# A change to a kernel

A Trainium2 kernel in raw Bass for eight cores. Each change is traced through the code before it is run; then its result is given, and at the end why.

## The inputs

From the reference program:

~~~python
kernel_name = 'mk_sandwich_d1_jaxref_2048_f36910'
def setup_inputs(seed: int = 0):
    np.random.seed(seed)
    _w = jnp.asarray
    def _L0_attn_setup():
        import jax, jax.numpy as jnp
        import numpy as np
        BATCH, SEQ, EMBED, STATE = (4, 2048, 2048, 16)
        key = jax.random.key(seed)
        ks = jax.random.split(key, 8)
        s = 0.02
        return {'x': jax.random.normal(ks[0], (BATCH, SEQ, EMBED), jnp.float32), 'proj_in_w': jax.random.normal(ks[1], (EMBED, EMBED), jnp.float32) * s, 'proj_in_b': jnp.zeros((EMBED,), jnp.float32), 'proj_out_w': jax.random.normal(ks[2], (EMBED, EMBED), jnp.float32) * s, 'proj_out_b': jnp.zeros((EMBED,), jnp.float32), 'A': jax.random.normal(ks[3], (EMBED, STATE), jnp.float32) * 0.01, 'B_w': jax.random.normal(ks[4], (STATE, EMBED), jnp.float32) * s, 'C_w': jax.random.normal(ks[5], (EMBED, STATE), jnp.float32) * s, 'D_param': jnp.ones((EMBED,), jnp.float32)}
    _L0_attn_in = _L0_attn_setup()
    def _L0_ffn_setup():
        import jax, jax.numpy as jnp
        import numpy as np
        HIDDEN = 2048
        INTER = 8192
        B, S = (4, 1024)
        def _qmatmul(x, w_int8, scale):
            y = jnp.einsum('bsh,ho->bso', x, w_int8.astype(x.dtype))
            return y * scale
        key = jax.random.key(seed)
        ks = jax.random.split(key, 7)
        x = jax.random.normal(ks[0], (B, S, HIDDEN), dtype=jnp.float32)
        w_gate = jax.random.randint(ks[1], (HIDDEN, INTER), -128, 128, dtype=jnp.int32).astype(jnp.int8)
        w_up = jax.random.randint(ks[2], (HIDDEN, INTER), -128, 128, dtype=jnp.int32).astype(jnp.int8)
        w_down = jax.random.randint(ks[3], (INTER, HIDDEN), -128, 128, dtype=jnp.int32).astype(jnp.int8)
        s_gate = jax.random.uniform(ks[4], (INTER,), dtype=jnp.float32) * 0.02 + 0.001
        s_up = jax.random.uniform(ks[5], (INTER,), dtype=jnp.float32) * 0.02 + 0.001
        s_down = jax.random.uniform(ks[6], (HIDDEN,), dtype=jnp.float32) * 0.02 + 0.001
        return {'x': x, 'w_gate': w_gate, 'w_up': w_up, 'w_down': w_down, 's_gate': s_gate, 's_up': s_up, 's_down': s_down}
    _L0_ffn_in = _L0_ffn_setup()
    _d = {
        "L0_attn_x": _L0_attn_in["x"],
        "L0_attn_proj_in_w": _L0_attn_in["proj_in_w"],
        "L0_attn_proj_in_b": _L0_attn_in["proj_in_b"],
        "L0_attn_proj_out_w": _L0_attn_in["proj_out_w"],
        "L0_attn_proj_out_b": _L0_attn_in["proj_out_b"],
        "L0_attn_A": _L0_attn_in["A"],
        "L0_attn_B_w": _L0_attn_in["B_w"],
        "L0_attn_C_w": _L0_attn_in["C_w"],
        "L0_attn_D_param": _L0_attn_in["D_param"],
        "L0_ffn_w_gate": _L0_ffn_in["w_gate"],
        "L0_ffn_w_up": _L0_ffn_in["w_up"],
        "L0_ffn_w_down": _L0_ffn_in["w_down"],
        "L0_ffn_s_gate": _L0_ffn_in["s_gate"],
        "L0_ffn_s_up": _L0_ffn_in["s_up"],
        "L0_ffn_s_down": _L0_ffn_in["s_down"],
    }
    _x0 = _d["L0_attn_x"]
    _d["L0_attn_x"] = jax.random.normal(jax.random.fold_in(jax.random.key(seed), 1), (4, 2048, 2048), dtype=_x0.dtype)
    del _x0
    return _d
~~~

## The kernel

This version passes the check below. Parts that the changes do not touch are left out, as marked.

~~~python
import contextlib
import numpy as np
import ml_dtypes
import concourse.bass as bass
import concourse.mybir as mybir
from concourse.bass_utils import run_bass_kernel_spmd
F32 = mybir.dt.float32
BF16 = mybir.dt.bfloat16
I8 = mybir.dt.int8
U8 = mybir.dt.uint8
AF = mybir.ActivationFunctionType
ALU = mybir.AluOpType
D = 2048
DT = 16
TOUT = 1024
PAD = 64
T = PAD + TOUT
# ... lines 18 to 20 left out
IT = 64
EPS = 1e-5
# ... lines 23 to 32 left out
N_BW, N_CW, N_WO, N_FF = DT, DT + 1, DT + 2, DT + 12
NF = 4
QP = IT // 2
OP = DT // 2
CH = 8
# ... lines 38 to 44 stand in the diff
    early += [(t, w) for t in (4, 5, 6) for w in (0, 1)]
    early += [(t, 2) for t in range(4)]
    late = [(t, w) for t in range(4, DT) for w in ((2,) if t < 7 else (0, 1, 2))]
    return early, late
# ... lines 49 to 61 left out
def seven_units():
    units = []
    for c in range(QP // CH):
        for q in range(CH * c + (1 if c else NF), CH * c + CH + 1):
            if q < QP:
                units += [("g", q, 0), ("u", q, 0)]
        if c < QP // CH - 1:
            units += [("d", c, o) for o in range(OP)]
    return units
SU = seven_units()
NU = len(SU)
# ... lines 73 to 79 stand in the diff
INP_BANK.update({g: (0, 1, 2, 3, 6, 7)[i % 6] for i, g in enumerate(LATE)})
PACK_CAST = {k: k - 2 for k in range(2, 8)} | {k: k - 3 for k in range(9, 15)}
RG = {g: i for i, g in enumerate(read_groups())}
OUT = {g[1:]: i for i, g in enumerate([g for g in read_groups() if g[0] == "out"])}
# ... lines 84 to 88 left out
def build_program():
    nc = bass.Bass("TRN2", target_bir_lowering=False)
    d_xp = nc.dram_tensor("xpad", [128, DT * PAD], F32, kind="ExternalInput").ap()
    d_x = nc.dram_tensor("xT", [128, DT * TOUT], F32, kind="ExternalInput").ap()
# ... lines 93 to 99 left out
    d_wgu = nc.dram_tensor("wgu_q", [QP, 2, 128, 4096], I8, kind="ExternalInput").ap()
    d_wd = nc.dram_tensor("wd_q", [QP // CH, OP, 128, 4096], I8, kind="ExternalInput").ap()
# ... lines 102 to 104 left out
    d_out = nc.dram_tensor("out_xT", [128, DT * TOUT], F32, kind="ExternalOutput").ap()
    d_y = nc.dram_tensor("y_part", [OP, 128, 2048], F32, kind="Internal").ap()
# ... lines 107 to 109 left out
    pb = [es.enter_context(nc.psum_tensor(f"pb{i}", [128, 512], F32))
          for i in range(8)]
    def sem(name):
        return es.enter_context(nc.semaphore(name))
# ... lines 114 to 119 left out
    def REG(name, off, part, cols, dtype):
        return nc.alloc_sbuf_tensor_at(name, [part, cols], dtype,
                                       offset=arena_base + off).ap()
    O_X = 0
    O_XN = 65536
    O_F = O_XN + 34816
    O_PK = O_F + 34816
    O_TMP = O_PK + 24576
    O_RING = O_F + 65536
    O_CON = O_RING + R * 4096
    O_M1 = O_CON + 1792
    O_S = O_M1 + 4096
    XT = REG("XT", O_X, 128, DT * TOUT, F32)
    XN = REG("XN", O_XN, 128, DT * T, BF16)
    XP = REG("XP", O_F, 128, DT * T, BF16)
# ... lines 135 to 137 left out
    COLS = REG("COLS", O_CON, 128, 192, F32)
    AVGB = REG("AVGB", O_CON + 768, 128, 128, BF16)
    AVGF = REG("AVGF", O_CON + 1024, 128, 128, F32)
    EO = REG("EO", O_CON + 1536, 128, 128, BF16)
    M1 = REG("M1", O_M1, 128, TOUT, F32)
    SGC, SUC = COLS[:, 0:64], COLS[:, 64:128]
    SDC, BOUTC = COLS[:, 128:144], COLS[:, 144:160]
    DCOL, BINC = COLS[:, 160:176], COLS[:, 176:192]
# ... lines 146 to 165 left out
    VAR = REG("VAR", O_TMP + 4096, 128, 512, F32)
    FUS = REG("FUS", O_X, 128, 9 * 7 * 512, BF16)
    XF = REG("XF", O_F, 128, 5 * 8 * 512, BF16)
# ... lines 169 to 175 stand in the diff
        ((O_M1, O_M1 + 2048, O_S), (O_S + 2048, O_S + 4096, O_S + 6144)))]
    NSG = REG("NSG", O_CON + 1536, 128, 64, F32)
    NSD = BINC
    YS = REG("YS", O_M1, 128, 512, F32)
    YQ = REG("YQ", O_M1 + 2048, 128, 512, F32)
# ... lines 181 to 186 stand in the diff
        return XT[:, j * TOUT + c0:j * TOUT + c1]
    def XNj(j, c0, c1):
        return XN[:, j * T + c0:j * T + c1]
    def XPj(j, c0, c1):
        return XP[:, j * T + c0:j * T + c1]
# ... lines 192 to 197 left out
    def FU(q, f):
        c0 = ((q % 9) * 7 + f - 1) * 512
        return FUS[:, c0:c0 + 512]
    def XFORM(f, p):
# ... lines 202 to 205 left out
        c0 = ((4, 1, 3, 7, 6).index(f) * 8 + p) * 512
        return XF[:, c0:c0 + 512]
    def FRAW(q, i):
        return FR[:, (2 * q + i) * 512:(2 * q + i + 1) * 512]
    def GAP(g):
        return XNF[:, 1088 * g + 288:1088 * g + 800]
    def GQ(q, k):
        return GAP(4 * (q % 2) + k)
    def YQD(o, k):
        return GAP(4 * ((o + 1) % 2) + k)
    def YE(w, t):
# ... lines 217 to 224 stand in the diff
        return RING[:, (n % R) * 2048:(n % R + 1) * 2048]
    xpad3 = XPAD.rearrange("p (j c) -> p j c", j=DT)
    xn3 = XN.rearrange("p (j c) -> p j c", j=DT)
# ... lines 228 to 237 stand in the diff
    sig3 = SIGA.rearrange("p (j s) -> p j s", j=DT)
    sig83 = SIG8.rearrange("p (j s) -> p j s", j=DT)
    pkf4 = [p.rearrange("p (j o s) -> p j o s", j=8, o=NO) for p in PKF]
    NPAD = PAD - A0
    xpad_in, a_in, const_in, out_st = sem("xpad_in"), sem("a_in"), sem("const_in"), sem("out_st")
    x_in = [[sem(f"x_in{w}_{q}") for q in range(4)] for w in range(3)]
    ring_in = [sem(f"ring_in{i}") for i in range(R)]
    wx_in = [sem(f"wx_in{i}") for i in range(6)]
    sig_exp, sig_vec = sem("sig_exp"), sem("sig_vec")
    l1_cast, l1_sq, l1_stat = sem("l1_cast"), sem("l1_sq"), sem("l1_stat")
    l1_mean, l1_act, l1_var = sem("l1_mean"), sem("l1_act"), sem("l1_var")
    l1_pad, l1_sub, xn_vec = sem("l1_pad"), sem("l1_sub"), sem("xn_vec")
    inp_mm, xp_act = sem("inp_mm"), sem("xp_act")
    pow_done, pack_act = sem("pow_done"), sem("pack_act")
    z_mm, sp_act, dr_vec = sem("z_mm"), sem("sp_act"), sem("dr_vec")
    grp_mm, grp_out = sem("grp_mm"), sem("grp_out")
    tap_done, ss_mm, ss_act = sem("tap_done"), sem("ss_mm"), sem("ss_act")
    sq_act, st_mm = sem("sq_act"), sem("st_mm")
    ch_mean, ch_act, ch_var = sem("ch_mean"), sem("ch_act"), sem("ch_var")
    nrm_sub, nrm_mul, nrm_add = sem("nrm_sub"), sem("nrm_mul"), sem("nrm_add")
    q2_act, q2_mm, x2_sub, x2n_vec = sem("q2_act"), sem("q2_mm"), sem("x2_sub"), sem("x2n_vec")
    x1_st = sem("x1_st")
    neg_vec = sem("neg_vec")
    fl_mm, fl_gate, fl_fuse, fl_copy = sem("fl_mm"), sem("fl_gate"), sem("fl_fuse"), sem("fl_copy")
    xf_vec, fl_form = sem("xf_vec"), sem("fl_form")
    a_mm, b_mm, c_mm, d_mm = sem("a_mm"), sem("b_mm"), sem("c_mm"), sem("d_mm")
    n2_act, n23_act, s1_act, silu_act = sem("n2_act"), sem("n23_act"), sem("s1_act"), sem("silu_act")
    wsum_vec = sem("wsum_vec")
    c21_vec, d_vec, c12_vec = sem("c21_vec"), sem("d_vec"), sem("c12_vec")
    c11_vec, c22_vec = sem("c11_vec"), sem("c22_vec")
# ... lines 268 to 274 stand in the diff
        e.wait_ge(ring_in[n % R], 16 * (n // R + 1))
    def act_table(e, set_name):
        from concourse.hw_specs import get_activation_tables
        sid = list(get_activation_tables(nc.m.arch).keys()).index(set_name)
# ... lines 279 to 286 left out
    def wout_wait(e, t):
        if t < 8:
            ring_wait(e, N_WO + t)
        elif t < 14:
            e.wait_ge(wx_in[t - 8], 16)
        else:
            ring_wait(e, N_WO + t - 6)
    def sync_program(e):
        e.dma_start(out=XPAD, in_=d_xp).then_inc(xpad_in, 16)
        for w, (m0, m1) in enumerate(MAINW):
            if w == 1:
                ring_wait(e, 0)
            if w == 2:
                ring_wait(e, 2)
# ... lines 301 to 303 left out
        for w in range(2):
            for j0 in range(0, DT, 2):
                e.wait_ge(nrm_add, 16 * w + j0 + 2)
                e.dma_start(out=o_dr[:, j0:j0 + 2, 512 * w:512 * w + 512],
                            in_=x_sb[:, j0:j0 + 2, 512 * w:512 * w + 512]).then_inc(x1_st, 16)
        def part_in(c, o):
            s = (o + 1) % 2
            q = CH * c + 7 + o % 2
            e.wait_ge(y_st[s], 16 * (4 * c + o // 2))
            e.wait_ge(fuse_vec, 4 * (q - NF + 1))
            e.dma_start(out=gaps[:, 4 * s:4 * s + 4, 288:800], in_=y_dr[o]).then_inc(y_ld[s], 16)
        def part_out(c, o):
            s = (o + 1) % 2
            if c == 0:
                e.wait_ge(c22_vec, UI[("d", c, o)] + 1)
                e.wait_ge(c11_vec, UI[("d", c, o)] + 1)
                e.wait_ge(c12_vec, UI[("d", c, o)] + 1)
                e.wait_ge(c21_vec, UI[("d", c, o)] + 1)
            else:
                e.wait_ge(yadd_vec, 4 * (OP * (c - 1) + o + 1))
            e.dma_start(out=y_dr[o], in_=gaps[:, 4 * s:4 * s + 4, 288:800]).then_inc(y_st[s], 16)
        for c in range(QP // CH - 1):
            if c > 0:
                part_in(c, 0)
                part_in(c, 1)
            for o in range(OP):
# ... lines 330 to 337 stand in the diff
                e.wait_ge(y_st[1], 16 * 12)
                e.wait_ge(fuse_vec, 4 * (QP - 1 - NF))
# ... lines 340 to 352 stand in the diff
        def ring_load(n):
            dst = RT(n)[0:16, :] if n == N_CW else RT(n)
            e.dma_start(out=dst, in_=ring_src[n]).then_inc(ring_in[n % R], 16)
# ... lines 356 to 373 left out
        for t in list(range(8)) + [14, 15]:
            e.wait_ge(grp_mm, RG[("out", 1, t)] + 1)
            ring_load(N_WO + (t if t < 8 else t - 6) + R)
# ... lines 377 to 397 stand in the diff
            e.dma_start(out=dst, in_=src).then_inc(const_in, 16)
        act_table(e, "natural_log_exp_and_others")
        e.wait_ge(a_in, 16)
        e.activation(out=SIG8, in_=SIGA, func=AF.Exp, scale=-1.0).then_inc(sig_exp, 1)
        def ln1_squares(w):
            a1 = AW[w][1]
            m0, m1 = MAINW[w]
            if w == 0:
                e.wait_ge(xpad_in, 16)
                e.activation(out=xq3[:, :, A0:PAD], in_=xpad3[:, :, A0:PAD],
                             func=AF.Square).then_inc(l1_sq, 1)
            for j in range(DT):
                if j % 4 == 0:
                    e.wait_ge(x_in[w][j // 4], 16)
                e.activation(out=XPj(j, m0 + PAD, a1), in_=Xj(j, m0, m1),
                             func=AF.Square).then_inc(l1_sq, 1)
        def ln1_rstd(w):
# ... lines 415 to 419 left out
            e.activation(out=L1V[:, 0:n], in_=pb[bs][:, 0:n], func=AF.Square).then_inc(l1_act, 1)
            e.copy(out=M1[:, m0:m1], in_=pb[bs][:, m0 + PAD - a0:n]).then_inc(l1_mean, 1)
            e.wait_ge(l1_var, w + 1)
            e.activation(out=L1V[:, 0:n], in_=L1V[:, 0:n], func=AF.Ln).then_inc(l1_act, 1)
            e.wait_ge(l1_act, 3 * w + 2)
            e.activation(out=L1I[:, 0:n], in_=L1V[:, 0:n], func=AF.Exp, scale=-0.5).then_inc(l1_act, 1)
        def xp_evict(t, w):
            a0, a1 = AW[w]
            e.wait_ge(inp_mm, INP[(t, w)] + 1)
            e.activation(out=XPj(t, a0, a1), in_=pb[INP_BANK[(t, w)]][:, 0:a1 - a0],
                         func=AF.Identity, bias=BINC[:, t:t + 1]).then_inc(xp_act, 1)
# ... lines 431 to 449 left out
        for k, (t, w) in enumerate(LATE):
            xp_evict(t, w)
            if k + 1 in PACK_CAST:
                h, g = divmod(PACK_CAST[k + 1], NG)
                e.wait_ge(pow_done, pow_vec(g, h))
                e.copy(out=PK[:, (g * DT + 8 * h) * 128:(g * DT + 8 * h + 8) * 128],
                       in_=PKF[g % 2]).then_inc(pack_act, 1)
        for w, (a0, a1) in enumerate(AW):
# ... lines 458 to 464 left out
            e.activation(out=SPT[:, 0:n], in_=SPT[:, 0:n], func=AF.Exp, scale=-1.0).then_inc(sp_act, 1)
            e.wait_ge(sp_act, 3 * w + 2)
            e.activation(out=SPT[:, 0:n], in_=SPT[:, 0:n], func=AF.Ln, bias=1.0).then_inc(sp_act, 1)
        def state_copy(w):
            e.wait_ge(ss_mm, w + 1)
            e.copy(out=SST[w], in_=pb[6 + w][0:16, 0:512]).then_inc(ss_act, 1)
        def out_square(w, t):
# ... lines 472 to 475 left out
            e.activation(out=SQ[(n + 1) % 2], in_=YW(w, t), func=AF.Square).then_inc(sq_act, 1)
        def rstd(c, bs, mean_ap):
            if bs is not None:
                e.copy(out=MB, in_=pb[bs][:, 0:512]).then_inc(ch_mean, 1)
            e.activation(out=VAR, in_=mean_ap, func=AF.Square).then_inc(ch_act, 1)
            e.wait_ge(ch_var, c + 1)
            e.activation(out=VAR, in_=VAR, func=AF.Ln).then_inc(ch_act, 1)
            e.wait_ge(ch_act, 3 * c + 2)
            e.activation(out=INV, in_=VAR, func=AF.Exp, scale=-0.5).then_inc(ch_act, 1)
        def x1_square(w, j):
            k = 16 * w + j
            e.wait_ge(nrm_add, k + 1)
            if k >= 2:
                e.wait_ge(q2_mm, k - 1)
            e.activation(out=SQ[2 + j % 2], in_=XW(w, j), func=AF.Square).then_inc(q2_act, 1)
# ... lines 491 to 497 left out
        for t in range(2, DT):
            if t < 10:
                x1_square(0, 2 * t - 4)
            if t == 10:
                e.wait_ge(q2_mm, 16)
                e.wait_ge(nrm_add, 16)
# ... lines 504 to 510 left out
        def fill_gate(h, q, i):
# ... lines 512 to 516 left out
            e.activation(out=GF[i], in_=pb[i][:, 0:512], func=AF.Silu,
                         scale=(SGC if h else NSG)[:, col:col + 1]).then_inc(fl_gate, 1)
# ... lines 519 to 539 left out
        e.wait_ge(nrm_add, 32)
# ... lines 541 to 544 left out
        e.wait_ge(x1_st, 256)
        for q in range(NF):
# ... lines 547 to 550 left out
            e.copy(out=FU(q, 2), in_=FRAW(q, 0)).then_inc(fl_copy, 1)
        def free_unit(u):
            kind, x, o = SU[u]
            if kind == "g":
                e.wait_ge(c12_vec, u + 1)
                e.wait_ge(c22_vec, u + 1)
                e.wait_ge(c11_vec, u + 1)
            elif kind == "u":
                e.wait_ge(fuse_vec, 4 * (x - NF + 1))
            elif x == 0:
                e.wait_ge(c12_vec, u + 1)
                e.wait_ge(c22_vec, u + 1)
                e.wait_ge(c11_vec, u + 1)
            else:
                e.wait_ge(yadd_vec, 4 * (OP * (x - 1) + o + 1))
        def silu(u, k):
            q = SU[u][1]
            e.wait_ge((c11_vec, c12_vec, c21_vec, c22_vec)[k], u + 1)
# ... lines 569 to 571 left out
            e.activation(out=GQ(q, k), in_=GQ(q, k), func=AF.Silu,
                         scale=(SGC if k % 2 else NSG)[:, col:col + 1]).then_inc(silu_act, 1)
        for u, (kind, x, o) in enumerate(SU):
# ... lines 575 to 581 left out
            e.copy(out=n2, in_=pb[UB[u % 3]][:, 0:512]).then_inc(n2_act, 1)
            e.wait_ge(b_mm, u + 1)
            e.copy(out=s1, in_=pb[PBK[u % 2]][:, 0:512]).then_inc(s1_act, 1)
# ... lines 585 to 587 left out
            e.wait_ge(c_mm, u + 1)
            e.copy(out=n23, in_=pb[UB[u % 3]][:, 0:512]).then_inc(n23_act, 1)
            if u > 0 and SU[u - 1][0] == "g":
# ... lines 591 to 620 stand in the diff
        e.wait_ge(sig_vec, 1)
        e.reciprocal(out=SIGA, in_=SIG8).then_inc(sig_vec, 1)
        e.wait_ge(sig_vec, 2)
# ... lines 624 to 637 left out
        def ln1_apply(w):
# ... lines 639 to 644 left out
            e.scalar_tensor_tensor(out=L1V[:, 0:n], in0=pb[bq][:, 0:n], scalar=EPS,
                                   in1=L1V[:, 0:n], op0=ALU.add,
# ... lines 647 to 657 left out
            for j0 in range(0, DT, 2):
                for j in (j0, j0 + 1):
# ... lines 660 to 663 left out
                if j0 == 0:
                    e.wait_ge(l1_act, 3 * w + 3)
                for j in (j0, j0 + 1):
# ... lines 667 to 693 left out
        for w, (a0, a1) in enumerate(AW):
            n = a1 - a0
            e.wait_ge(sp_act, 3 * w + 3)
            e.scalar_tensor_tensor(out=DR[:, a0:a1], in0=pb[ZB[w]][:, 0:n], scalar=0.0,
                                   in1=SPT[:, 0:n], op0=ALU.max, op1=ALU.add).then_inc(dr_vec, 1)
# ... lines 699 to 723 left out
        def y_state(w, t):
            i = RG[("y", w, t)]
            c0 = PAD + 512 * w
            e.wait_ge(grp_mm, i + 1)
            e.scalar_tensor_tensor(out=XPj(t, c0, c0 + 512), in0=XPj(t, c0, c0 + 512),
                                   scalar=DCOL[:, t:t + 1], in1=pb[i % 4][:, 0:512],
                                   op0=ALU.mult, op1=ALU.add).then_inc(grp_out, 1)
        def out_evict(w, t):
            i = RG[("out", w, t)]
            e.wait_ge(grp_mm, i + 1)
            e.scalar_tensor_tensor(out=YW(w, t), in0=pb[i % 4][:, 0:512], scalar=BOUTC[:, t:t + 1],
                                   in1=YW(w, t), op0=ALU.add, op1=ALU.add).then_inc(grp_out, 1)
        def variance(c, bq):
            e.wait_ge(ch_act, 3 * c + 1)
            e.scalar_tensor_tensor(out=VAR, in0=pb[bq][:, 0:512], scalar=EPS, in1=VAR,
                                   op0=ALU.add, op1=ALU.subtract).then_inc(ch_var, 1)
        def norm_head(w, j0, c):
            e.wait_ge(ch_act, 3 * c + 3)
            for j in (j0, j0 + 1):
                k = 16 * w + j
                if k >= 2:
                    e.wait_ge(nrm_mul, k - 1)
                if j < 2 and w > 0:
                    e.wait_ge(x2n_vec, 16)
                e.tensor_sub(out=T1[j % 2], in0=YW(w, j), in1=MB).then_inc(nrm_sub, 1)
            for j in (j0, j0 + 1):
                k = 16 * w + j
                e.wait_ge(nrm_sub, k + 1)
                if k >= 2:
                    e.wait_ge(nrm_add, k - 1)
                e.tensor_mul(out=T2[j % 2], in0=T1[j % 2], in1=INV).then_inc(nrm_mul, 1)
        def norm_add(w, j):
            e.wait_ge(nrm_mul, 16 * w + j + 1)
            e.tensor_add(out=XW(w, j), in0=XW(w, j), in1=T2[j % 2]).then_inc(nrm_add, 1)
# ... lines 758 to 833 left out
        for j0 in range(0, 8, 2):
            x2n_pair(1, j0, 3)
        fill_first(3)
        for j0 in range(8, DT, 2):
# ... lines 838 to 869 left out
        def forms(q, r11, r12, r21, r22, done):
# ... lines 871 to 874 left out
            e.tensor_sub(out=FU(q, 7), in0=r21, in1=r22).then_inc(done, 1)
        e.wait_ge(x1_st, 256)
# ... lines 877 to 894 left out
        def gate_free(q):
            if q > CH:
                c = (q - 1) // CH - 1
                e.wait_ge(y_st[q % 2], 16 * (4 * c + (4 if q - 1 > CH * (c + 1) or q % 2 else 0)))
# ... lines 899 to 930 left out
        def c11(u):
# ... lines 932 to 941 left out
            else:
                e.wait_ge(yadd_vec, 4 * (OP * (x - 1) + o) + 1)
                e.wait_ge(c12_vec, u + 1)
            e.wait_ge(d_mm, u + 1)
            e.wait_ge(s1_act, u + 1)
            e.tensor_sub(out=dst, in0=pb[VB[u % 3]][:, 0:512], in1=s1).then_inc(c11_vec, 1)
        def c22(u):
# ... lines 949 to 953 left out
            elif kind == "d" and x == 0:
                dst = YQD(o, 3)
            else:
                e.wait_ge(c11_vec, u + 1)
            e.tensor_add(out=dst, in0=pb[UB[u % 3]][:, 0:512], in1=s1).then_inc(c22_vec, 1)
        def fuse(u, k):
# ... lines 960 to 963 left out
            last = q >= QP - CH
            dst = (FU(q, 2), FU(q, 3) if last else BT[q % 2][:, 0:512],
                   FU(q, 4) if last else BT[q % 2][:, 512:1024], FU(q, 5))[k]
            e.wait_ge((c11_vec, c12_vec, c21_vec, c22_vec)[k], u + 1)
            e.wait_ge(silu_act, n + (3, 2, 1, 4)[k])
            if k in (1, 2) and not last and q - NF >= 2:
                e.wait_ge(form_vec, 5 * (q - NF - 1))
            e.scalar_tensor_tensor(out=dst, in0=src, scalar=SUC[:, col:col + 1], in1=GQ(q, k),
                                   op0=ALU.mult, op1=ALU.mult).then_inc(fuse_vec, 1)
        def y_add(u, k):
# ... lines 974 to 976 left out
            e.wait_ge((c11_vec, c12_vec, c21_vec, c22_vec)[k], u + 1)
# ... lines 978 to 980 left out
        for u in range(NU + 1):
            before = SU[u - 1] if u else ("", 0, 0)
            if u < NU:
                c21(u)
            if u + 1 < NU:
# ... lines 986 to 1003 left out
            if u + 1 < NU:
                weight_sum(u + 1, "7")
                weight_sum(u + 1, "6")
            if u < NU:
                dsum(u)
                c12(u)
            if before[0] == "u" and before[1] < QP - CH:
                q = before[1]
# ... lines 1012 to 1064 stand in the diff
            n = a1 - a0
            bs, bq = LNB[w]
            if w == 0:
                e.wait_ge(const_in, 80)
# ... lines 1069 to 1072 left out
            for j in range(DT):
                e.wait_ge(l1_cast, 16 * w + j + 2)
                e.matmul(pb[bs][:, 0:n], AVGB, XNj(j, a0, a1), start=j == 0, stop=j == DT - 1)
                e.wait_ge(l1_sq, 16 * w + j + 2)
                m = e.matmul(pb[bq][:, 0:n], AVGB, XPj(j, a0, a1), start=j == 0, stop=j == DT - 1)
            m.then_inc(l1_stat, 1)
        def bank_wait(t, w):
# ... lines 1080 to 1083 left out
            elif b > 3:
                e.wait_ge(l1_mean, 2)
                e.wait_ge(l1_var, 2)
        def in_proj_j(ts, w):
            a0, a1 = AW[w]
            for j in range(DT):
# ... lines 1090 to 1092 left out
                for t in ts:
                    if j == 0:
                        ring_wait(e, t)
# ... lines 1096 to 1100 left out
        def in_proj_t(t, ws):
            ring_wait(e, t)
# ... lines 1103 to 1125 left out
        ring_wait(e, N_BW)
# ... lines 1127 to 1145 left out
        def state_sum(w):
            e.wait_ge(tap_done, tap_adds(w + 1, 5))
            e.wait_ge(dr_vec, 4)
            for o in range(NO):
                c0 = 7 + 512 * w - o
# ... lines 1151 to 1170 left out
        def x1_stat(w, j):
            if j == 0:
                e.wait_ge(ch_act, 1 + 6 * w)
                e.wait_ge(ch_mean, w + 1)
# ... lines 1175 to 1205 left out
        ring_wait(e, N_CW)
# ... lines 1207 to 1221 left out
        def fill_wait(h, q, kind, i):
            k = 2 * (NF * h + q) + kind
            n = 2 * (NF * h + q) + i
            ring_wait(e, N_FF + 2 * k)
            ring_wait(e, N_FF + 2 * k + 1)
# ... lines 1227 to 1230 left out
        def fill_mm(h, q, kind, i, j):
            n = N_FF + 2 * (2 * (NF * h + q) + kind)
            p = j // 2
            slot = n if j % 2 == i else n + 1
# ... lines 1235 to 1264 left out
        def rhs(u, f, p):
            kind, x, o = SU[u]
            return FU(CH * x + p, f) if kind == "d" else XFORM(f, p)
        def product(u, bank, g, f, start, stop):
            n = N_FF + 2 * (K_SU + u)
# ... lines 1270 to 1272 left out
            else:
                ring_wait(e, n)
                wt = QA(n, 0 if g == "3" else 1)
# ... lines 1276 to 1279 left out
        def phase_a(u):
            kind, x, o = SU[u]
            if u == 0:
# ... lines 1283 to 1285 left out
                e.wait_ge(ch_act, 10)
                e.wait_ge(ch_var, 4)
            if kind == "d" and o == 0:
                e.wait_ge(fl_form, 5 * NF)
                e.wait_ge(fl_copy, NF)
                e.wait_ge(form_vec, 5 * (CH * x + CH - NF))
            if u >= 3:
                e.wait_ge(c11_vec, u - 2)
                e.wait_ge(c22_vec, u - 2)
# ... lines 1295 to 1305 left out
        def phase_d(u):
# ... lines 1307 to 1309 left out
            product(u, UB[u % 3], "6", 6, False, True).then_inc(d_mm, 1)
        for u in range(NU):
            phase_a(u)
            phase_b(u)
            if u:
# ... lines 1315 to 1364 stand in the diff
            sync_program(e)
        @block.gpsimd
        def _(e):
            gpsimd_program(e)
        @block.scalar
        def _(e):
            scalar_program(e)
        @block.vector
        def _(e):
            vector_program(e)
        @block.tensor
        def _(e):
# ... lines 1377 to 1423 left out
def _prep_core(x, b, h):
    f32 = np.float32
    xt = np.ascontiguousarray(x[b].T.astype(f32))
    main = xt[:, h * TOUT:(h + 1) * TOUT]
    pad = np.zeros((D, PAD), f32) if h == 0 else xt[:, TOUT - PAD:TOUT]
# ... lines 1429 to 1451 left out
~~~

## The check

Each version is built for the chip and then run in the instruction-level simulator with its race detector on. The run must end, and the outputs must be finite and agree with the reference within bounds. A version can fail by a data race, a semaphore race, a deadlock, NaN or inf, wrong values, a read of memory that it has not written, or a refusal by the build. The simulator fills memory that was never written with NaN and refuses most reads of bytes that still belong to an earlier tile.

## Change 1, to the kernel above

~~~diff
--- before.py
+++ after.py
@@ -38,7 +38,7 @@
 GSEQ = {"2": 0, "1": 1, "5": 2, "7": 3, "6": 4}
 VB, UB, PBK = (0, 1, 2), (3, 4, 5), (6, 7)
 DB = (0, 2, 3, 5)
-PAIR_AT = (20, 22, 23, 25, 26, 28, 29, 31)
+PAIR_AT = [(20, 23, 26, 29, 32, 33, 34, 36), (37, 38, 39, 40, 41, 42, 43, 44)]
 def inproj_groups():
     early = [(0, 0), (1, 0), (2, 0), (3, 0)]
     early += [(t, 1) for t in range(4)]
@@ -73,7 +73,8 @@
 UI = {x: i for i, x in enumerate(SU)}
 K_SU = 4 * NF
 K_DP = K_SU + NU
-NK = K_DP + 2 * OP
+NK = K_DP + OP // 2
+LAST = [(0, 512), (512, 256), (768, 256)]
 EARLY, LATE = inproj_groups()
 INP = {g: i for i, g in enumerate(EARLY + LATE)}
 INP_BANK = {g: i % 4 for i, g in enumerate(EARLY)}
@@ -169,7 +170,10 @@
     GSUM = [REG(f"GSUM{i}", O_F + 40960 + 10240 * i, 128, 5 * 1024, BF16) for i in range(2)]
     FR = REG("FR", O_F + 51200, 128, 2 * NF * 512, BF16)
     BT = [REG(f"BT{i}", O_F + 61440 + 2048 * i, 128, 2 * 512, BF16) for i in range(2)]
-    XR = REG("XR", O_F, 128, DT * TOUT, F32)
+    WD2 = REG("WD2", O_F, 128, OP // 2 * 4096, BF16)
+    T2H = REG("T2H", O_F + 32768, 128, DT * 512, F32)
+    T2Q = [REG(f"T2Q{i}", O_F + 32768 + 16384 * i, 128, DT * 256, F32) for i in range(2)]
+    XBQ = REG("XBQ", O_X, 128, 9 * 7 * 256, F32)
     XNF = REG("XNF", O_XN, 128, DT * T // 2, F32)
     GF = [REG("GF0", O_S, 128, 512, F32), REG("GF1", O_M1, 128, 512, F32)]
     SN = [[REG(f"SN{i}_{k}", o, 128, 512, F32) for k, o in enumerate(t)] for i, t in enumerate(
@@ -181,6 +185,9 @@
     MBE = REG("MBE", O_S, 128, 512, BF16)
     INVE = REG("INVE", O_S + 1024, 128, 512, BF16)
     VARE = REG("VARE", O_S + 2048, 128, 512, F32)
+    MB5 = REG("MB5", O_M1 + 1024, 128, 256, BF16)
+    INV5 = REG("INV5", O_M1 + 1536, 128, 256, BF16)
+    VAR5 = REG("VAR5", O_M1 + 3072, 128, 256, F32)
     T1E = [REG(f"T1E{i}", O_S + 4096 + 1024 * i, 128, 512, BF16) for i in range(2)]
     SQE = [REG(f"SQE{i}", O_S + 6144 + 1024 * i, 128, 512, BF16) for i in range(2)]
     def Xj(j, c0, c1):
@@ -217,8 +224,28 @@
         if w == 0:
             return YW(t % 2, t)
         return FU(24 + t // 2, 6 if t % 2 else 1)
-    def XRW(w, j):
-        return XR[:, j * TOUT + 512 * w:j * TOUT + 512 * w + 512]
+    def YEQ(ph, t):
+        if ph == 0:
+            return YE(0, t)
+        return YE(1, t)[:, 256 * ph - 256:256 * ph]
+    def TZ(ph, t):
+        if ph == 0:
+            return T2H[:, 512 * t:512 * t + 512]
+        return T2Q[ph - 1][:, 256 * t:256 * t + 256]
+    def T1Q(t):
+        if t < 14:
+            return FUS[:, 5 * 3584 + 256 * t:5 * 3584 + 256 * t + 256]
+        return T1E[t % 2][:, 0:256]
+    def XB(t):
+        c0 = (((24 + t - 8) % 9) * 7 + 6) * 256
+        return XBQ[:, c0:c0 + 256]
+    def YGAP(i):
+        return GAP(2 * (i // 2 % 4) + i % 2)[:, 0:LAST[i // DT][1]]
+    def WD(o, half, k):
+        if o < OP // 2:
+            return QA(N_FF + 2 * (K_DP + o) + half, k)
+        c0 = (2 * (o - OP // 2) + half) * 2048 + 1024 * k
+        return WD2[:, c0:c0 + 1024]
     def QA(n, k):
         return RT(n)[:, 1024 * k:1024 * k + 1024]
     def RT(n):
@@ -228,10 +255,12 @@
     xq3 = XP.rearrange("p (j c) -> p j c", j=DT)
     x_sb = XT.rearrange("p (j c) -> p j c", j=DT)
     x_dr = d_x.rearrange("p (j c) -> p j c", j=DT)
-    xr_sb = XR.rearrange("p (j c) -> p j c", j=DT)
+    t2h_sb = T2H.rearrange("p (j c) -> p j c", j=DT)
+    t2q_sb = [v.rearrange("p (j c) -> p j c", j=DT) for v in T2Q]
+    xbq = XBQ.rearrange("p (s f c) -> p s f c", s=9, f=7)
     gaps = XNF.rearrange("p (g c) -> p g c", g=8)
     y_dr = [d_y[o].rearrange("p (k c) -> p k c", k=4) for o in range(OP)]
-    y_half = [d_y[o].rearrange("p (i h c) -> p i h c", i=2, h=2) for o in range(OP)]
+    y_half = [d_y[o].rearrange("p (i c) -> p i c", i=2) for o in range(OP)]
     xnw = XN.rearrange("p (i g c) -> p g i c", i=8, g=2)
     xfm = XF.rearrange("p (f i c) -> p f i c", f=5, i=8)
     o_dr = d_out.rearrange("p (j c) -> p j c", j=DT)
@@ -268,7 +297,9 @@
     fuse_vec, form_vec, yadd_vec = sem("fuse_vec"), sem("form_vec"), sem("yadd_vec")
     y_st, y_ld = [sem(f"y_st{i}") for i in range(2)], [sem(f"y_ld{i}") for i in range(2)]
     ye_ld = [sem(f"ye_ld{i}") for i in range(4)]
-    dp_mm, dp_vec = sem("dp_mm"), sem("dp_vec")
+    wd_in = [sem(f"wd_in{i}") for i in range(OP // 2)]
+    dp_mm, dp_vec, xb_in, fin_st = sem("dp_mm"), sem("dp_vec"), sem("xb_in"), sem("fin_st")
+    fs_mm, t2_out = sem("fs_mm"), [sem(f"t2_out{i}") for i in range(2)]
     y_act, ysq_act, ys_vec, yq_vec, yst_mm = (
         sem("y_act"), sem("ysq_act"), sem("ys_vec"), sem("yq_vec"), sem("yst_mm"))
     def ring_wait(e, n):
@@ -330,8 +361,9 @@
                 part_out(c, o)
                 if c > 0 and o + 2 < OP:
                     part_in(c, o + 2)
-        for i in range(2 * OP):
-            h, o = divmod(i, OP)
+        for i in range(3 * OP):
+            ph, o = divmod(i, OP)
+            c0, n = LAST[ph]
             g = 2 * (i % 4)
             if i == 0:
                 e.wait_ge(y_st[0], 16 * 12)
@@ -340,13 +372,24 @@
             if i == 2:
                 e.wait_ge(fuse_vec, 4 * (QP - NF))
             if i >= 4:
-                e.wait_ge(y_act, 2 * (i - 4) + 2)
-            e.dma_start(out=gaps[:, g:g + 2, 288:800], in_=y_half[o][:, :, h, :]).then_inc(ye_ld[i % 4], 16)
+                e.wait_ge(dp_vec, 2 * (i - 4) + 2)
+            e.dma_start(out=gaps[:, g:g + 2, 288:288 + n],
+                        in_=y_half[o][:, :, c0:c0 + n]).then_inc(ye_ld[i % 4], 16)
+            if i == 2 * OP:
+                e.wait_ge(d_mm, NU)
+                e.wait_ge(x1_st, 256)
+                e.dma_start(out=xbq[:, 6:9, 6, :], in_=o_dr[:, 8:11, 768:1024]).then_inc(xb_in, 16)
+                e.dma_start(out=xbq[:, 0:5, 6, :], in_=o_dr[:, 11:16, 768:1024]).then_inc(xb_in, 16)
+        for j0 in range(8, DT, 2):
+            e.wait_ge(nrm_add, 32 + j0 - 8 + 2)
+            e.dma_start(out=o_dr[:, j0:j0 + 2, 768:1024],
+                        in_=t2q_sb[1][:, j0:j0 + 2, :]).then_inc(fin_st, 16)
+        e.wait_ge(fin_st, 64)
     ring_src = [d_win[t] for t in range(DT)] + [d_bw, d_cw]
     ring_src += [d_wout[t] for t in list(range(8)) + [14, 15]]
     unit_src = [d_wgu[q, k] for _ in range(2) for q in range(NF) for k in range(2)]
     unit_src += [d_wd[x, o] if kind == "d" else d_wgu[x, kind == "u"] for kind, x, o in SU]
-    unit_src += [d_wd[QP // CH - 1, o] for _ in range(2) for o in range(OP)]
+    unit_src += [d_wd[QP // CH - 1, o] for o in range(OP // 2)]
     for src in unit_src:
         ring_src += [src[:, 0:2048], src[:, 2048:4096]]
     def gpsimd_program(e):
@@ -377,21 +420,32 @@
         for k in range(NK - R // 2):
             if k < K_SU:
                 e.wait_ge(fl_mm, 2 * k + 2)
-            elif k < K_DP:
+            else:
                 e.wait_ge(c_mm, k - K_SU + 1)
                 e.wait_ge(wsum_vec, 5 * (k - K_SU + 1))
-            else:
-                e.wait_ge(dp_mm, 2 * (k - K_DP) + 2)
             ring_load(N_FF + 2 * k + R)
             ring_load(N_FF + 2 * k + R + 1)
+        e.wait_ge(d_mm, NU)
+        for i in range(OP // 2):
+            for half in range(2):
+                c0 = (2 * i + half) * 2048
+                e.dma_start(out=WD2[:, c0:c0 + 2048],
+                            in_=d_wd[QP // CH - 1, OP // 2 + i][:, 2048 * half:2048 * half + 2048]
+                            ).then_inc(wd_in[i], 16)
         e.wait_ge(x1_st, 256)
-        for w in range(2):
-            for j0 in range(0, DT, 2):
-                e.wait_ge(nrm_mul, 16 * (2 + w) + j0 + 2)
-                e.dma_start(out=o_dr[:, j0:j0 + 2, 512 * w:512 * w + 512],
-                            in_=xr_sb[:, j0:j0 + 2, 512 * w:512 * w + 512],
+        for j0 in range(0, DT, 2):
+            e.wait_ge(nrm_mul, 32 + j0 + 2)
+            e.dma_start(out=o_dr[:, j0:j0 + 2, 0:512], in_=t2h_sb[:, j0:j0 + 2, :],
+                        accum_op=ALU.add).then_inc(t2_out[j0 // 8], 16)
+        for ph in (1, 2):
+            c0 = LAST[ph][0]
+            for j0 in range(0, DT if ph == 1 else 8, 4):
+                e.wait_ge(nrm_mul, 32 + 16 * ph + j0 + 4)
+                e.dma_start(out=o_dr[:, j0:j0 + 4, c0:c0 + 256], in_=t2q_sb[ph - 1][:, j0:j0 + 4, :],
                             accum_op=ALU.add).then_inc(out_st, 16)
-        e.wait_ge(out_st, 256)
+        e.wait_ge(t2_out[0], 64)
+        e.wait_ge(t2_out[1], 64)
+        e.wait_ge(out_st, 96)
     def scalar_program(e):
         e.dma_start(out=SIGA, in_=d_a).then_inc(a_in, 16)
         for dst, src in [(AVGB, d_avgb), (COLS, d_cols), (AVGF, d_avgf), (MASK, d_mask), (EO, d_eo)]:
@@ -591,30 +645,46 @@
                 silu(u - 1, 0)
                 silu(u - 1, 3)
         act_table(e, "natural_log_exp_and_others")
-        def down(i):
-            w, t = divmod(i, DT)
+        def y_scale(i):
+            ph, t = divmod(i, DT)
+            e.wait_ge(ye_ld[i // 2 % 4], 16 * (i // 8 + 1))
+            e.activation(out=YGAP(i), in_=YGAP(i), func=AF.Identity,
+                         scale=(SDC if ph else NSD)[:, t:t + 1]).then_inc(y_act, 1)
+        def y_square(i):
+            ph, t = divmod(i, DT)
             e.wait_ge(dp_vec, i + 1)
-            e.activation(out=YE(w, t), in_=GAP(2 * (i // 2 % 4) + i % 2), func=AF.Identity,
-                         scale=(SDC if w else NSD)[:, t:t + 1]).then_inc(y_act, 1)
-            e.wait_ge(y_act, i + 1)
-            if i >= 2:
+            if ph == 2 and t >= 2:
+                e.wait_ge(fs_mm, t - 1)
+            elif i >= 2:
                 e.wait_ge(yq_vec, i - 1)
-            e.activation(out=SQE[i % 2], in_=YE(w, t), func=AF.Square).then_inc(ysq_act, 1)
-        def last_rstd(c):
-            e.wait_ge(yst_mm, c - 3)
-            if c == 5:
+            e.activation(out=SQE[i % 2][:, 0:LAST[ph][1]], in_=YEQ(ph, t),
+                         func=AF.Square).then_inc(ysq_act, 1)
+        def last_rstd(ph):
+            c, n = 4 + ph, LAST[ph][1]
+            mb, inv, var = ((MBE, INVE, VARE), (MB5, INV5, VAR5), (MBE, INVE, VARE))[ph]
+            p = pb[(6, 6, 1)[ph]][:, 0:n]
+            if ph == 2:
+                e.wait_ge(fs_mm, DT)
                 e.wait_ge(nrm_mul, 48)
-            e.copy(out=MBE, in_=pb[6][:, 0:512]).then_inc(ch_mean, 1)
-            e.activation(out=VARE, in_=pb[6][:, 0:512], func=AF.Square).then_inc(ch_act, 1)
+            else:
+                e.wait_ge(yst_mm, ph + 1)
+            e.copy(out=mb[:, 0:n], in_=p).then_inc(ch_mean, 1)
+            e.activation(out=var[:, 0:n], in_=p, func=AF.Square).then_inc(ch_act, 1)
             e.wait_ge(ch_var, c + 1)
-            e.activation(out=VARE, in_=VARE, func=AF.Ln).then_inc(ch_act, 1)
+            e.activation(out=var[:, 0:n], in_=var[:, 0:n], func=AF.Ln).then_inc(ch_act, 1)
             e.wait_ge(ch_act, 3 * c + 2)
-            e.activation(out=INVE, in_=VARE, func=AF.Exp, scale=-0.5).then_inc(ch_act, 1)
-        for i in range(2 * DT):
-            down(i)
+            e.activation(out=inv[:, 0:n], in_=var[:, 0:n], func=AF.Exp, scale=-0.5).then_inc(ch_act, 1)
+        for i in range(3):
+            y_scale(i)
+        for i in range(3 * DT):
+            if i + 3 < 3 * DT:
+                y_scale(i + 3)
+            y_square(i)
             if i == DT + 2:
-                last_rstd(4)
-        last_rstd(5)
+                last_rstd(0)
+            if i == 2 * DT + 2:
+                last_rstd(1)
+        last_rstd(2)
     def vector_program(e):
         e.wait_ge(sig_exp, 1)
         e.tensor_scalar_add(out=SIG8, in0=SIG8, scalar1=1.0).then_inc(sig_vec, 1)
@@ -1012,53 +1082,85 @@
                 e.wait_ge(fuse_vec, 4 * (q - NF + 1))
                 forms(q, FU(q, 2), BT[q % 2][:, 0:512], BT[q % 2][:, 512:1024], FU(q, 5), form_vec)
         def down_add(i):
-            g = GAP(2 * (i // 2 % 4) + i % 2)
+            ph, t = divmod(i, DT)
+            n = LAST[ph][1]
             e.wait_ge(dp_mm, i + 1)
-            e.wait_ge(ye_ld[i // 2 % 4], 16 * (i // 8 + 1))
-            e.tensor_add(out=g, in0=pb[DB[i % 4]][:, 0:512], in1=g).then_inc(dp_vec, 1)
+            e.wait_ge(y_act, i + 1)
+            e.scalar_tensor_tensor(out=YEQ(ph, t), in0=pb[DB[i % 4]][:, 0:n],
+                                   scalar=(SDC if ph else NSD)[:, t:t + 1], in1=YGAP(i),
+                                   op0=ALU.mult, op1=ALU.add).then_inc(dp_vec, 1)
         def y_sums(i):
-            w, t = divmod(i, DT)
-            e.wait_ge(y_act, i + 1)
+            ph, t = divmod(i, DT)
+            n = LAST[ph][1]
+            e.wait_ge(dp_vec, i + 1)
             if t == 0:
-                if w == 1:
+                if ph == 1:
                     e.wait_ge(yst_mm, 1)
-                e.tensor_copy(out=YS, in_=YE(w, t)).then_inc(ys_vec, 1)
+                e.tensor_copy(out=YS[:, 0:n], in_=YEQ(ph, t)).then_inc(ys_vec, 1)
                 e.wait_ge(ysq_act, i + 1)
-                e.tensor_copy(out=YQ, in_=SQE[i % 2]).then_inc(yq_vec, 1)
+                e.tensor_copy(out=YQ[:, 0:n], in_=SQE[i % 2][:, 0:n]).then_inc(yq_vec, 1)
             else:
                 e.wait_ge(ys_vec, i)
-                e.tensor_add(out=YS, in0=YS, in1=YE(w, t)).then_inc(ys_vec, 1)
+                e.tensor_add(out=YS[:, 0:n], in0=YS[:, 0:n], in1=YEQ(ph, t)).then_inc(ys_vec, 1)
                 e.wait_ge(ysq_act, i + 1)
                 e.wait_ge(yq_vec, i)
-                e.tensor_add(out=YQ, in0=YQ, in1=SQE[i % 2]).then_inc(yq_vec, 1)
-        def last_var(c):
-            e.wait_ge(ch_act, 3 * c + 1)
-            e.scalar_tensor_tensor(out=VARE, in0=pb[7][:, 0:512], scalar=EPS, in1=VARE,
+                e.tensor_add(out=YQ[:, 0:n], in0=YQ[:, 0:n], in1=SQE[i % 2][:, 0:n]).then_inc(yq_vec, 1)
+        def last_var(ph):
+            n = LAST[ph][1]
+            var = (VARE, VAR5, VARE)[ph][:, 0:n]
+            e.wait_ge(ch_act, 3 * (4 + ph) + 1)
+            e.scalar_tensor_tensor(out=var, in0=pb[(7, 7, 4)[ph]][:, 0:n], scalar=EPS, in1=var,
                                    op0=ALU.add, op1=ALU.subtract).then_inc(ch_var, 1)
-        def last_pair(w, j0):
-            b, c = 2 + w, 4 + w
+        def last_pair(ph, j0):
+            b, c, n = 2 + ph, 4 + ph, LAST[ph][1]
+            mb, inv = ((MBE, INVE), (MB5, INV5))[ph]
             e.wait_ge(ch_act, 3 * c + 3)
-            e.wait_ge(ch_mean, 3 + w)
-            e.wait_ge(d_mm, NU)
+            e.wait_ge(ch_mean, 3 + ph)
+            if ph == 0:
+                e.wait_ge(d_mm, NU)
+            else:
+                e.wait_ge(t2_out[0], 64)
             for j in (j0, j0 + 1):
-                if j >= 2 or w:
+                if j >= 2 or ph:
                     e.wait_ge(nrm_mul, 16 * b + j - 1)
-                e.tensor_sub(out=T1E[j % 2], in0=YE(w, j), in1=MBE).then_inc(nrm_sub, 1)
+                e.tensor_sub(out=T1E[j % 2][:, 0:n], in0=YEQ(ph, j), in1=mb[:, 0:n]).then_inc(nrm_sub, 1)
             for j in (j0, j0 + 1):
                 e.wait_ge(nrm_sub, 16 * b + j + 1)
-                e.tensor_mul(out=XRW(w, j), in0=T1E[j % 2], in1=INVE).then_inc(nrm_mul, 1)
-        for i in range(2 * DT + 1):
-            if i < 2 * DT:
-                down_add(i)
-            if i > 0:
+                e.tensor_mul(out=TZ(ph, j), in0=T1E[j % 2][:, 0:n], in1=inv[:, 0:n]).then_inc(nrm_mul, 1)
+        def last_sub(j):
+            e.tensor_sub(out=T1Q(j), in0=YEQ(2, j), in1=MBE[:, 0:256]).then_inc(nrm_sub, 1)
+        def last_mul(j):
+            e.wait_ge(nrm_sub, 64 + j + 1)
+            e.tensor_mul(out=TZ(2, j), in0=T1Q(j), in1=INVE[:, 0:256]).then_inc(nrm_mul, 1)
+        for i in range(3 * DT):
+            down_add(i)
+            if 0 < i <= 2 * DT:
                 y_sums(i - 1)
             if i == DT + 3:
-                last_var(4)
-            if i in PAIR_AT:
-                last_pair(0, 2 * PAIR_AT.index(i))
-        last_var(5)
-        for j0 in range(0, DT, 2):
-            last_pair(1, j0)
+                last_var(0)
+            if i == 2 * DT + 3:
+                last_var(1)
+            for ph in range(2):
+                if i in PAIR_AT[ph]:
+                    last_pair(ph, 2 * PAIR_AT[ph].index(i))
+        e.wait_ge(nrm_mul, 64)
+        last_var(2)
+        e.wait_ge(ch_mean, 5)
+        for j in range(8):
+            last_sub(j)
+        e.wait_ge(ch_act, 21)
+        e.wait_ge(t2_out[1], 64)
+        for j in range(8):
+            last_mul(j)
+        for j in range(8, DT):
+            last_sub(j)
+        e.wait_ge(xb_in, 32)
+        for j0 in range(8, DT, 2):
+            last_mul(j0)
+            last_mul(j0 + 1)
+            for j in (j0, j0 + 1):
+                e.wait_ge(nrm_mul, 64 + j + 1)
+                e.tensor_add(out=TZ(2, j), in0=TZ(2, j), in1=XB(j)).then_inc(nrm_add, 1)
     def tensor_program(e):
         def ln1_stats(w):
             a0, a1 = AW[w]
@@ -1315,50 +1417,70 @@
                 phase_d(u - 1)
             phase_c(u)
         phase_d(NU - 1)
-        def down_mm(i, q, last):
-            w, t = divmod(i, DT)
-            n = N_FF + 2 * (K_DP + i // 2)
-            p, r = q - (QP - CH), t % 2
+        def down_mm(i, q):
+            ph, t = divmod(i, DT)
+            n = LAST[ph][1]
+            o, r = divmod(t, 2)
+            p = q - (QP - CH)
             if q == QP - CH:
-                ring_wait(e, n)
-                ring_wait(e, n + 1)
+                if o < OP // 2:
+                    ring_wait(e, N_FF + 2 * (K_DP + o))
+                    ring_wait(e, N_FF + 2 * (K_DP + o) + 1)
+                else:
+                    e.wait_ge(wd_in[o - OP // 2], 32)
                 if i >= 4:
                     e.wait_ge(dp_vec, i - 3)
             if q == QP - 1 and i < 4:
                 e.wait_ge(fuse_vec, 4 * (QP - NF))
-            b = pb[DB[i % 4]][:, 0:512]
             for k in range(2):
-                slot = n if k == r else n + 1
-                m = e.matmul(b, QA(slot, r)[:, p * 128:(p + 1) * 128],
-                             FU(q, ((2, 4), (3, 5))[w][k]),
+                f = (2, 4)[k] if ph == 0 else (3, 5)[k]
+                c0 = 256 if ph == 2 else 0
+                m = e.matmul(pb[DB[i % 4]][:, 0:n], WD(o, 0 if k == r else 1, r)[:, p * 128:(p + 1) * 128],
+                             FU(q, f)[:, c0:c0 + n],
                              start=q == QP - CH and k == 0, stop=q == QP - 1 and k == 1)
             if q == QP - 1:
                 m.then_inc(dp_mm, 1)
-        def final_stats(w):
-            if w:
+        def final_stats(ph):
+            n = LAST[ph][1]
+            if ph:
                 e.wait_ge(ch_act, 13)
                 e.wait_ge(ch_mean, 3)
                 e.wait_ge(ch_var, 5)
             else:
                 e.wait_ge(s1_act, NU)
-            e.wait_ge(ys_vec, 16 * w + 16)
-            e.matmul(pb[6][:, 0:512], AVGF, YS, start=True, stop=True)
-            e.wait_ge(yq_vec, 16 * w + 16)
-            e.matmul(pb[7][:, 0:512], AVGF, YQ, start=True, stop=True).then_inc(yst_mm, 1)
+            e.wait_ge(ys_vec, 16 * ph + 16)
+            e.matmul(pb[6][:, 0:n], AVGF, YS[:, 0:n], start=True, stop=True)
+            e.wait_ge(yq_vec, 16 * ph + 16)
+            e.matmul(pb[7][:, 0:n], AVGF, YQ[:, 0:n], start=True, stop=True).then_inc(yst_mm, 1)
+        def tile_stat(t):
+            if t == 0:
+                e.wait_ge(c11_vec, NU)
+                e.wait_ge(c22_vec, NU)
+            i = 2 * DT + t
+            e.wait_ge(dp_vec, i + 1)
+            e.matmul(pb[1][:, 0:256], AVGB, YEQ(2, t), start=t == 0, stop=t == DT - 1)
+            e.wait_ge(ysq_act, i + 1)
+            e.matmul(pb[4][:, 0:256], AVGB, SQE[i % 2][:, 0:256], start=t == 0,
+                     stop=t == DT - 1).then_inc(fs_mm, 1)
         e.wait_ge(c11_vec, NU - 1)
         e.wait_ge(c22_vec, NU - 1)
         e.wait_ge(fuse_vec, 4 * (QP - 1 - NF))
         for i in range(4):
             for q in range(QP - CH, QP - 1):
-                down_mm(i, q, False)
+                down_mm(i, q)
         for i in range(4):
-            down_mm(i, QP - 1, True)
-        for i in range(4, 2 * DT):
+            down_mm(i, QP - 1)
+        for i in range(4, 3 * DT):
             for q in range(QP - CH, QP):
-                down_mm(i, q, False)
+                down_mm(i, q)
             if i == DT + 1:
                 final_stats(0)
-        final_stats(1)
+            if i == 2 * DT + 1:
+                final_stats(1)
+            if i >= 2 * DT + 2:
+                tile_stat(i - 2 * DT - 2)
+        tile_stat(DT - 2)
+        tile_stat(DT - 1)
     with nc.Block() as block:
         @block.sync
         def _(e):
~~~

### Trace

1. The hunks in order.
 - `PAIR_AT` becomes two lists; `NK` drops to `K_DP + OP // 2`; `LAST` gives three column phases (0,512), (512,256), (768,256).
 - SBUF: `XR` goes. WD2 (O_F, 32768 B), T2H (O_F+32768, 32768 B), T2Q (the halves of T2H), XBQ (an fp32 view of FUS) and MB5/INV5/VAR5 (in O_M1) come in, with helpers YEQ, TZ, T1Q, XB, YGAP, WD.
 - Semaphores: `wd_in`, `xb_in`, `fin_st`, `fs_mm`, `t2_out` are new.
 - Sync: 24 part loads, two `xb_in` loads, four final stores.
 - GpSimd: fewer ring loads, eight WD2 loads, 8 + 6 accumulating stores.
 - ScalarE: `y_scale` three ahead, `y_square`, three `last_rstd`.
 - VectorE: `down_add` now scales and adds; a direct tail for phase 2.
 - TensorE: 48 `down_mm` groups; `tile_stat` on banks 1 and 4.

2. Ring. Do the kept weights survive all phases? Units K_DP..K_DP+3 take eight slots, and `WD(o, ...)` reads them when o < 4. The loads use `range(NK - R // 2)`. R is left out. At R = 8 the last k is K_DP-1, which waits `c_mm` NU and `wsum_vec` 5·NU, both reachable. The printed regions end at O_S+8192 = 179968 + 4096·R, so R = 8 makes 212736 of about 208 KiB before the base, and the new regions lie inside old ones. With R = 8 nothing overwrites the eight slots afterwards.

3. WD2. The bytes previously held XF (40960 B from O_F). `e.wait_ge(d_mm, NU)` precedes the loads, after the last product of the last unit. The pieces are (2i+half)·2048, matching `c0 = (2 * (o - OP // 2) + half) * 2048 + 1024 * k`. Two loads per `wd_in[i]`, and the wait is for 32, the full total. The int8 to bf16 cast is on the GpSimd queue, which the Trainium skill's DMA page requires for casts.

4. Part loads. Pair m uses gaps 2(m%4) and +1; `YGAP(i)` uses 2(i//2%4)+i%2, the same. `y_half` is now two rows of 1024 columns. Old half h lay at 512h in each row, so starts 0, 512, 768 agree. Reload m=4 waits `dp_vec` 2, and m=23 waits 40: tiles of pair m-4. `down_add` waits `y_act` and reads the gap, so both the in-place scaling and the read are finished. `ye_ld` thresholds: tile 47 wants 16·(5+1)=96, and each semaphore gets six loads. No two loads on one semaphore are in flight together.

5. Scale arithmetic. Old: scale·(PSUM+gap). New: gap·scale by ScalarE, then PSUM·scale + gap. Phase 0 uses NSD and 1, 2 use SDC on both sides. One PSUM tensor input, one SBUF input and a [P,1] fp32 scalar are legal on VectorE. YE(0,t) is `YW(t%2,t)`; its definition is left out, so its separation from the gaps rests on the existing use. YE(1,t) is field 1 or 6 of q = 24..31, while `down_mm` reads fields 2 to 5.

6. Does the three-ahead scaling hang? At trip i ScalarE needs the pair of tile i+3, whose load needs `dp_vec` of at most i-3. The earlier `y_square` has already required i. At i=18 `last_rstd(0)` needs `ch_var` 5, from VectorE trip 19: `down_add(19)` needs `y_act` 20, issued at ScalarE trip 16; `y_sums(18)` needs `ysq_act` 19, done just before. `final_stats(0)`, after `down_mm(17)`, needs `ys_vec` 16 from VectorE trip 16. No cycle.

7. Phase 1 statistics. `final_stats(1)` after `down_mm(33)` needs `ys_vec` and `yq_vec` 32, from VectorE trip 32, which needs `dp_mm` 33, issued earlier. ScalarE trip 34: `y_square(34)` wants `fs_mm` 1. `tile_stat(0)` follows `down_mm(34)` and needs `dp_vec` 33 and `ysq_act` 33, both earlier. `last_rstd(1)` then wants `ch_var` 6 from VectorE trip 35, whose `y_act` 36 was issued at ScalarE trip 32. `last_pair(1,0)` at trip 37 wants `ch_act` 18, now reachable.

8. Do MB5, INV5, VAR5 hit the running sums? Phase 1 uses YS bytes 0..1023 and YQ bytes 2048..3071 of O_M1. MB5 is 1024..1535, INV5 1536..2047, VAR5 3072..4095. The phase 0 readers of those upper halves ended at `yst_mm` 1; `last_rstd(1)` waits 2. Banks 6 and 7 are rewritten only after `ch_act` 13, `ch_mean` 3, `ch_var` 5.

9. SQE reuse. Tile 32 waits `yq_vec` 31 and tile 33 waits 32; `y_sums` stops at tile 31, giving exactly 32. From t=2 the wait is `fs_mm` t-1, the reader of that buffer. `tile_stat(15)` gives `fs_mm` 16.

10. Banks 1 and 4. NU: 28 q's times 2 plus 24 d units = 80. Unit 79 has VB 1, UB 4; `tile_stat(0)` waits `c11_vec` and `c22_vec` at NU, the last subtract and add on them. `DB` is (0,2,3,5) and the phase 0/1 stats are on 6 and 7, so the open group shares no bank. AVGB and the moving operands are bf16. `last_rstd(2)` reads bank 1 and `last_var(2)` bank 4, after the last matmul.

11. T2H and T2Q. T2H covers old XF, GSUM, FR and BT bytes; phase 0 pairs wait `d_mm` NU, and the matmuls consumed all `form_vec` increments before that. T2Q[0] is T2H tiles 0..7, guarded by `t2_out[0]` 64 (four stores); T2Q[1] is tiles 8..15, guarded by `t2_out[1]` 64 before the first `last_mul`. The lists hold eight trips each, ending at 36 and 44, so `nrm_mul` reaches 48 and 64, satisfying GpSimd's waits of phases 0 and 1 and the `nrm_mul, 64` wait.

12. XB and T1Q. XB(8..10) are slots 6..8, XB(11..15) slots 0..4, field 7, matching the slices `6:9` and `0:5` with rows 8:11 and 11:16. Field 7 differs from YE's 1 and 6. T1Q fills slot 5: 14·256 = 3584 columns; q=23 was its last holder and was read before `d_mm` NU. T1Q(14), T1Q(15) use T1E, free at `nrm_mul` 64. Rows 8..15 of columns 768.. are loaded after `x1_st` 256 and stored back after `nrm_add`; GpSimd accumulates only rows 0..7 there, so the DRAM ranges are disjoint.

13. Tail counts. Is YEQ(2,j) visible to `last_sub`? `ch_mean` 5 follows `fs_mm` 16, which follows `dp_vec` 48, so a wait does separate writer and reader. MBE and INVE are rewritten after `nrm_mul` 48. `ch_act` reaches 21, `ch_var` 7, `nrm_sub` 64+j+1. `nrm_add` starts at 32 and sync waits 34..40. `fin_st` is 4·16 = 64; `out_st` is (4+2)·16 = 96.

14. Weighing. No printed line yields a fault. The riskiest access is T2Q[1] written over T2H tiles still being accumulated to DRAM; `e.wait_ge(t2_out[1], 64)` closes it. The remaining doubt is in omitted lines: R and YW. The forecast is a pass.

Verdict before the run: it passes the check (chance of passing: 83 in 100).

### Result

The version passed the check. It also gave the right result on a Trainium2 chip.

## Why change 1 passed

A near version failed with a semaphore race:

~~~text
SemaphoreRace: DVE (I-6806) waits for semaphore $103 out_st >= 64, which can be met by Pool (I-803) (incremented it to 16), Pool (I-805) (incremented it to 32), Pool (I-807) (incremented it to 48), Pool (I-809) (incremented it to 64) and also by Pool (I-809) (incremented it to 64), Pool (I-811) (incremented it to 80), Pool (I-813) (incremented it to 96), Pool (I-815) (incremented it to 112): on hardware the wait may pass after either.
~~~

From that version to this one:

~~~diff
--- before.py
+++ after.py
@@ -300,5 +300,5 @@
     wd_in = [sem(f"wd_in{i}") for i in range(OP // 2)]
     dp_mm, dp_vec, xb_in, fin_st = sem("dp_mm"), sem("dp_vec"), sem("xb_in"), sem("fin_st")
-    fs_mm = sem("fs_mm")
+    fs_mm, t2_out = sem("fs_mm"), [sem(f"t2_out{i}") for i in range(2)]
     y_act, ysq_act, ys_vec, yq_vec, yst_mm = (
         sem("y_act"), sem("ysq_act"), sem("ys_vec"), sem("yq_vec"), sem("yst_mm"))
@@ -437,5 +437,5 @@
             e.wait_ge(nrm_mul, 32 + j0 + 2)
             e.dma_start(out=o_dr[:, j0:j0 + 2, 0:512], in_=t2h_sb[:, j0:j0 + 2, :],
-                        accum_op=ALU.add).then_inc(out_st, 16)
+                        accum_op=ALU.add).then_inc(t2_out[j0 // 8], 16)
         for ph in (1, 2):
             c0 = LAST[ph][0]
@@ -444,5 +444,7 @@
                 e.dma_start(out=o_dr[:, j0:j0 + 4, c0:c0 + 256], in_=t2q_sb[ph - 1][:, j0:j0 + 4, :],
                             accum_op=ALU.add).then_inc(out_st, 16)
-        e.wait_ge(out_st, 224)
+        e.wait_ge(t2_out[0], 64)
+        e.wait_ge(t2_out[1], 64)
+        e.wait_ge(out_st, 96)
     def scalar_program(e):
         e.dma_start(out=SIGA, in_=d_a).then_inc(a_in, 16)
@@ -1118,5 +1120,5 @@
                 e.wait_ge(d_mm, NU)
             else:
-                e.wait_ge(out_st, 64)
+                e.wait_ge(t2_out[0], 64)
             for j in (j0, j0 + 1):
                 if j >= 2 or ph:
@@ -1148,5 +1150,5 @@
             last_sub(j)
         e.wait_ge(ch_act, 21)
-        e.wait_ge(out_st, 128)
+        e.wait_ge(t2_out[1], 64)
         for j in range(8):
             last_mul(j)
~~~

The place that could most easily break is the reuse of the T2H bytes. `T2Q[0]` is the first half of T2H (tiles 0 to 7) and `T2Q[1]` the second (tiles 8 to 15), while GpSimd's accumulating stores of phase 0 still read T2H. VectorE must know that four particular stores have finished.

In the near version all phase 0 stores incremented `out_st`, and VectorE waited `out_st` 64. The message says that I-803 to I-809 can meet that wait, and so can I-809 to I-815: it names seven stores, each adds 16, and either group of four completes 64. The wait therefore did not name the stores that read tiles 0 to 7. The rule is in the message; the Trainium skill's DMA page agrees, since two DMAs in flight on one semaphore fill each other's count.

Here `.then_inc(t2_out[j0 // 8], 16)` gives j0 = 0, 2, 4, 6 to `t2_out[0]` and 8 to 14 to `t2_out[1]`. Each semaphore gets four increments, 64 in all, and each VectorE wait asks for that whole total: `e.wait_ge(t2_out[0], 64)` before phase 1's products, `e.wait_ge(t2_out[1], 64)` before phase 2's. `out_st` keeps six stores and one wait for all 96.

The trace in hindsight. Step 11 decided it: four stores per `t2_out`, each wait for the full 64. Step 3 applied the same full-total reasoning to `wd_in`.

Step 4 gives no reason for "No two loads on one semaphore are in flight together", but it holds: the reload of pair m waits `dp_vec` 2(m-4)+2, and those adds waited, through `y_act`, for pair m-4's load.

Step 2 assumed R = 8, whose line is not printed, and step 5 left `YW` to its left-out definition; the pass shows that neither doubt hid a fault the check could find, and the chip run gave the right result too.

To carry over. When a buffer is reused in halves while several DMA stores read it, check that each half's stores have their own semaphore and that the wait asks for everything issued on it, or that every increment a partial count leaves out is ordered after the wait or after the increments that it counts.
